# A change to a kernel

A Trainium2 kernel in raw Bass. Each change is traced through the code before it is run; then its result is given, and at the end why.

## The inputs

From the reference program:

~~~python
kernel_name = 'mk_decoder_postln_d2_seqx_r8_4d0361'
~~~

The reference program's inputs, by name, type and shape:

~~~text
x: float32 [4, 256, 128]
ctx_1024: float32 [4, 256, 128]
L0_attn_Wq: float32 [128, 1024]
L0_attn_bq: float32 [1024]
L0_attn_Wk: float32 [128, 1024]
L0_attn_bk: float32 [1024]
L0_attn_Wv: float32 [128, 1024]
L0_attn_bv: float32 [1024]
L0_attn_Wo: float32 [1024, 128]
L0_attn_bo: float32 [128]
L0_xattn_Wq: float32 [128, 1024]
L0_xattn_Wkv: float32 [128, 2048]
L0_xattn_Wo: float32 [1024, 128]
L0_xattn_null_kv: float32 [2, 64]
L0_xattn_q_scale: float32 [64]
L0_xattn_k_scale: float32 [64]
L0_xattn_ln_in_g: float32 [128]
L0_xattn_ln_in_b: float32 [128]
L0_xattn_ln_ctx_g: float32 [128]
L0_xattn_ln_ctx_b: float32 [128]
L0_xattn_ln_out_g: float32 [128]
L0_xattn_ln_out_b: float32 [128]
L0_ffn_ln1_g: float32 [128]
L0_ffn_ln1_b: float32 [128]
L0_ffn_ln2_g: float32 [128]
L0_ffn_ln2_b: float32 [128]
L0_ffn_Wq: float32 [128, 128]
L0_ffn_bq: float32 [128]
L0_ffn_Wk: float32 [128, 128]
L0_ffn_bk: float32 [128]
L0_ffn_Wv: float32 [128, 128]
L0_ffn_bv: float32 [128]
L0_ffn_Wp: float32 [128, 128]
L0_ffn_bp: float32 [128]
L0_ffn_gate_W: float32 [128, 8]
L0_ffn_gate_b: float32 [8]
L0_ffn_exp_W1: float32 [8, 128, 512]
L0_ffn_exp_b1: float32 [8, 512]
L0_ffn_exp_W2: float32 [8, 512, 128]
L0_ffn_exp_b2: float32 [8, 128]
L1_attn_Wq: float32 [128, 128]
L1_attn_bq: float32 [128]
L1_attn_Wk: float32 [128, 128]
L1_attn_bk: float32 [128]
L1_attn_Wv: float32 [128, 128]
L1_attn_bv: float32 [128]
L1_ffn_w1_w: float32 [512, 128]
L1_ffn_w1_s: float32 [512]
L1_ffn_w2_w: float32 [512, 128]
L1_ffn_w2_s: float32 [512]
L1_ffn_h1_w: float32 [512, 512]
L1_ffn_h1_s: float32 [512]
L1_ffn_h2_w: float32 [512, 512]
L1_ffn_h2_s: float32 [512]
L1_ffn_w3_w: float32 [128, 512]
L1_ffn_w3_s: float32 [128]
~~~

## The kernel

This version passes the check below. Parts that the changes do not touch are left out, as marked.

~~~python
from contextlib import ExitStack
import concourse.bass as bass
from concourse import mybir
F32 = mybir.dt.float32
BF16 = mybir.dt.bfloat16
I32 = mybir.dt.int32
U32 = mybir.dt.uint32
ALU = mybir.AluOpType
ACT = mybir.ActivationFunctionType
AX = mybir.AxisListType
B, S, D = 4, 256, 128
P = 128
NC = B * S // P
CB = S // P
H, A = 16, 64
PAIRS = H // 2
HD = D // H
# ... lines 18 to 20 left out
NORM_EPS = 1e-12
# ... lines 22 to 34 left out
class Chain:
    def __init__(self, eng, sem, base=0):
        self.eng, self.sem, self.base, self.n = eng, sem, base, 0
    def done(self, ins):
        self.n += 1
        ins.then_inc(self.sem, 1)
    def step(self, ins):
        self.done(ins)
        self.eng.wait_ge(self.sem, self.base + self.n)
def decoder(nc, t, upto=99):
    ctx = ExitStack()
    with ctx:
        wide = ctx.enter_context(ExitStack())
        scope = [ctx]
        def sb(name, shape, dt=F32):
            return scope[0].enter_context(nc.sbuf_tensor(name, shape, dt))
        def sem(name):
            return ctx.enter_context(nc.semaphore(name))
        RING = 4
        ring = ctx.enter_context(nc.psum_tensor("ring", [P, RING, 512], F32))
        ptb = ctx.enter_context(nc.psum_tensor("ptb", [P, CB, 512], F32))
        obank = ctx.enter_context(nc.psum_tensor("obank", [P, 512], F32))
        misc = ctx.enter_context(nc.psum_tensor("misc", [P, 512], F32))
        x_res = sb("x_res", [P, NC, D])
        ctx_tok = sb("ctx_tok", [P, NC, D])
        cols = sb("cols", [P, NCOLS])
        rows = sb("rows", [P, NROWS])
        ident = sb("ident", [P, P])
# ... lines 63 to 69 left out
        def col(name, i=0, lo=0, hi=P):
            o = COLS[name][0] + i
            return cols[lo:hi, o:o + 1]
        def row(name):
            o, w = ROWS[name]
            return rows[:, o:o + w]
        def rowb(name, n):
            return row(name).unsqueeze(1).broadcast_to([P, n, ROWS[name][1]])
        st = sb("st", [P, NC, 6])
        mv = sb("mv", [P, NC, 2])
        veps = sb("veps", [P, NC])
        rstd = sb("rstd", [P, NC])
        xn_all = sb("xn_all", [P, NC * P])
        hat = sb("hat", [P, NC, D])
        y = sb("y", [P, CB, D])
        y2 = sb("y2", [P, CB, D])
        scrap = sb("scrap", [P, 1])
        scope[0] = wide
        A_wq, A_wk, A_wv = sb("A_wq", [P, H * A]), sb("A_wk", [P, H * A]), sb("A_wv", [P, H * A])
        A_wo = sb("A_wo", [P, PAIRS, D])
        B_wq, B_wkv = sb("B_wq", [P, H * A]), sb("B_wkv", [P, 2 * H * A])
        B_wo = sb("B_wo", [P, PAIRS, D])
        xTa, cn_all = sb("xTa", [P, NC * P]), sb("cn_all", [P, NC * P])
        vtok = [sb(f"vtok{i}", [P, CB, H * A]) for i in range(2)]
        ktok = [sb(f"ktok{i}", [P, CB, H * A]) for i in range(2)]
        ksq = sb("ksq", [P, CB * H, A])
        kss, krn = sb("kss", [P, CB * H]), sb("krn", [P, CB * H])
        qT = [sb(f"qT{i}", [P, S]) for i in range(2)]
        qT_all = [sb(f"qT_all{i}", [P, PAIRS, S]) for i in range(2)]
        qsq = sb("qsq", [P, PAIRS, S])
        kz = [sb(f"kz{i}", [P, 2, S]) for i in range(2)]
        probs = [sb(f"probs{i}", [P, CB, 2, S]) for i in range(4)]
        probsT = [sb(f"probsT{i}", [P, 2, CB, S]) for i in range(2)]
        oT = [sb(f"oT{i}", [P, PAIRS, S]) for i in range(2)]
        ssn = sb("ssn", [P, 2, 8 * PAIRS])
        rqt = sb("rqt", [P, 4 * PAIRS])
        def stats(n):
            return sb(n, [P, 2, PAIRS, CB, 2])
        negmax, sums, rsum, prq, nrq, snr, mins, pn, pnarg = map(
            stats, ["negmax", "sums", "rsum", "prq", "nrq", "snr", "mins", "pn", "pnarg"])
        pnt, pnT = sb("pnt", [P, CB, H]), sb("pnT", [H, S])
        nqk, wnull, blk = sb("nqk", [P, 1]), sb("wnull", [P, H]), sb("blk", [P, 2])
        nvz, nvwo = sb("nvz", [P, PAIRS, H]), sb("nvwo", [H, D])
        nkr, nks = sb("nkr", [P, A]), sb("nks", [P, 1])
        wtmp = ksq[:, 0:H, :]
# ... lines 115 to 117 left out
        loadA, loadC, loadX = sem("loadA"), sem("loadC"), sem("loadX")
        loadW = {n: sem("load_" + n) for n in ("A_wq", "A_wk", "A_wv", "A_wo", "B_wq", "B_wkv", "B_wo")}
        def ln_stats(ch, src, n):
            for i in range(n):
                ins = nc.vector.bn_stats(st[:, i, :], src(i))
            ch.step(ins)
            for i in range(n):
                ins = nc.vector.bn_aggr(mv[:, i, :], st[:, i, :])
            return ins
        def ln_power(ch, n):
            ch.step(nc.gpsimd.tensor_tensor(veps[:, 0:n], mv[:, 0:n, 1], const[:, 1, 0:n], ALU.add))
            return nc.gpsimd.tensor_tensor(rstd[:, 0:n], veps[:, 0:n], half[:, 0:n], ALU.pow)
        TL = 3
        NP = 2 * B * PAIRS
# ... lines 132 to 148 stand in the diff
            else:
                extras[s0 + 17].append(("X", b, 0))
                dve_extras[s0 + 15].append(("xnorm", b))
                dve_extras[s0 + 16].append(("xhat", b))
            for c in range(CB):
                extras[s0 + 12 + c].append(("out", bb, c))
            dve_extras[s0 + 14].append(("apply", bb))
            if cross:
# ... lines 157 to 169 stand in the diff
                misc_at["pair", s] = len(misc_at)
# ... lines 171 to 185 stand in the diff
        var_ready, rstd_ready = sem("var_ready"), sem("rstd_ready")
        xhat_ready, c_hat_ready = sem("xhat_ready"), sem("c_hat_ready")
        cstat, crstd, chat = sem("cstat"), sem("crstd"), sem("chat")
        null_ss, null_pow, null_ready, consts_ready = sem("null_ss"), sem("null_pow"), sem("null_ready"), sem("consts_ready")
        wide_dve, wide_pool = sem("wide_dve"), sem("wide_pool")
        def ln_rstd(pool, ch, n):
            pool.wait_ge(var_ready, n + 1)
            ch.step(nc.gpsimd.tensor_tensor(lve[:, :], lmv[:, n % 2, :, 1], const[:, 1, 0:CB], ALU.add))
            nc.gpsimd.tensor_tensor(lrs[:, n % 2, :], lve[:, :], half[:, 0:CB], ALU.pow).then_inc(rstd_ready, 1)
            return n + 1
# ... lines 196 to 204 stand in the diff
                for dst, src in [(C_wq, "C_wq"), (C_wk, "C_wk"), (C_wv, "C_wv"), (C_wp, "C_wp"), (M_gw, "M_gw"), (M_b2, "M_b2")]:
# ... lines 206 to 219 stand in the diff
                        act.wait_ge(o_done, g + 1)
                        if bb >= 2 and q == 0:
                            act.wait_ge(misc_done, misc_at["out", bb - 2, CB - 1] + 1)
                        if bb < B:
                            nc.scalar.activation(oT[bb % 2][:, q, :], obank[:, 0:S], ACT.Identity, bias=col("A_bv", q)).then_inc(o_free, 1)
                        else:
                            nc.scalar.copy(oT[bb % 2][:, q, :], obank[:, 0:S]).then_inc(o_free, 1)
                    if s < NP:
                        q = s % PAIRS
                        act.wait_ge(misc_done, misc_at["pair", s] + 1)
                        if s >= 2:
                            act.wait_ge(ring_done, ring_at["S", s - 2, 1] + 1)
                        lo, hi = slice(0, A), slice(A, P)
                        if s < B * PAIRS:
                            nc.scalar.activation(qT[s % 2][:, :], misc[:, 0:S], ACT.Identity, bias=col("A_bq", q), scale=-float(A) ** -0.5)
                            nc.scalar.activation(kz[s % 2][lo, 0, :], misc[lo, S:2 * S], ACT.Identity, bias=col("A_bk", q, 0, A))
                            ins = nc.scalar.activation(kz[s % 2][hi, 1, :], misc[hi, S:2 * S], ACT.Identity, bias=col("A_bk", q, A, P))
                        else:
# ... lines 238 to 243 stand in the diff
                        i = bb % 2
                        act.wait_ge(max_ready, g + 1)
                        if g >= 4:
                            act.wait_ge(pt_done, g - 3)
                        if bb >= B:
                            nc.scalar.activation(pn[:, i, q, :, :], pnarg[:, i, q, :, :], ACT.Exp)
                        for c in range(CB):
                            for h in range(2):
                                ins = nc.scalar.activation(
                                    probs[g % 4][:, c, h, :], ring[:, ring_at["S", g, c] % RING, h * S:(h + 1) * S], ACT.Exp,
# ... lines 254 to 265 stand in the diff
                            nc.scalar.copy(vtok[b % 2][:, c, hf * 512:(hf + 1) * 512], src).then_inc(ring_free, 1)
                        elif kind == "K":
                            if b >= 1 and r == 0:
                                act.wait_ge(ksum_ready, b)
                            if b >= 2 and r == 0:
                                act.wait_ge(misc_done, misc_at["pair", PAIRS * (B + b - 1) - 1] + 1)
                            nc.scalar.activation(ksq[:, c * H + hf * 8:c * H + hf * 8 + 8, :].rearrange("p h a -> p (h a)"), src, ACT.Square)
# ... lines 273 to 290 stand in the diff
                    n = ring_at[key]
                    if n >= RING:
                        pe.wait_ge(ring_free, n - RING + 1)
                    return ring[:, n % RING, :]
# ... lines 295 to 307 stand in the diff
                            ins = nc.tensor.matmul(misc[:, S:2 * S], A_wk[:, q * P:(q + 1) * P], xb, start=True, stop=True)
                        else:
                            if q == 0:
                                pe.wait_ge(khat_ready, bb - B + 1)
                            for c in range(CB):
                                ins = nc.tensor.transpose(misc[:, c * P:(c + 1) * P], ktok[bb % 2][:, c, q * P:(q + 1) * P], ident[:, :])
                        ins.then_inc(misc_done, 1)
                    if 1 <= s <= NP:
                        g = s - 1
                        bb, q = g // PAIRS, g % PAIRS
                        pe.wait_ge(misc_free, misc_at["pair", g] + 1)
                        qs = qT[g % 2][:, :] if bb < B else qT_all[bb % 2][:, q, :]
# ... lines 320 to 387 stand in the diff
                                ins = nc.tensor.transpose(misc[0:H, c * P:(c + 1) * P], pnt[:, c, :], ident[:, :])
                            ins.then_inc(misc_done, 1)
                        elif kind == "out":
                            c = r
                            misc_bank(e)
                            pe.wait_ge(loadW["A_wo" if b < B else "B_wo"], 16)
                            pe.wait_ge(o_free, PAIRS * (b + 1))
# ... lines 395 to 402 left out
                        elif kind in ("X", "CX"):
# ... lines 404 to 407 left out
                            ins.then_inc(misc_done, 1)
                        elif kind == "C":
                            misc_bank(e)
                            pe.wait_ge(chat, 4 * b + 4)
                            for i in range(4):
                                ins = nc.tensor.transpose(misc[:, i * P:(i + 1) * P], hat[:, 4 * b + i, :], ident[:, :])
                            ins.then_inc(misc_done, 1)
                        elif kind == "NV":
                            misc_bank(e)
                            pe.wait_ge(consts_ready, 3)
                            pe.wait_ge(loadW["B_wo"], 16)
# ... lines 419 to 424 stand in the diff
                dve.wait_ge(loadC, 16)
                nc.vector.tensor_scalar(cols[:, 0:PAIRS], cols[:, 0:PAIRS], -float(A) ** -0.5, None, ALU.mult).then_inc(consts_ready, 1)
                for i in range(2):
                    ins = nc.vector.memset(kz[i][:, :, :], 0.0)
                ins.then_inc(consts_ready, 1)
# ... lines 430 to 449 stand in the diff
                    for c in range(CB):
                        ins = nc.vector.bn_stats(lst[:, c, :], src[:, c, :])
                    ch.step(ins)
                    for c in range(CB):
                        ins = nc.vector.bn_aggr(lmv[:, i, c, :], lst[:, c, :])
                    ins.then_inc(var_ready, 1)
                    lns[0] += 1
                def ln_end(dst, src):
                    i = (lns[0] - 1) % 2
                    dve.wait_ge(rstd_ready, lns[0])
                    for c in range(CB):
                        ins = nc.vector.tensor_scalar(dst[:, c, :], src[:, c, :], lmv[:, i, c, 0:1], lrs[:, i, c:c + 1], ALU.subtract, ALU.mult)
                    return ins
                for s in range(STEPS):
# ... lines 464 to 470 left out
                    if 2 <= s <= NP + 1:
                        g = s - 2
                        bb, q = g // PAIRS, g % PAIRS
# ... lines 474 to 483 left out
                    if 1 <= s <= NP:
                        g = s - 1
                        bb, q = g // PAIRS, g % PAIRS
# ... lines 487 to 496 left out
                        if bb >= B:
                            if q == 0:
                                dve.wait_ge(rq_ready, bb - B + 1)
                            ch.step(ins)
                            ch.step(nc.vector.tensor_tensor(mins[:, i, q, :, :], mins[:, i, q, :, :], nulls(bb - B, q), ALU.min))
# ... lines 502 to 552 stand in the diff
                            if b < B:
                                nc.vector.tensor_tensor(y[:, r, :], misc[:, 0:D], x_res[:, CB * b + r, :], ALU.add).then_inc(misc_free, 1)
                            else:
                                nc.vector.tensor_copy(y[:, r, :], misc[:, 0:D]).then_inc(misc_free, 1)
                            if r == CB - 1:
                                dve.wait_ge(misc_free, misc_at[e] + 1)
                                ln_begin(y)
                        elif kind in ("X", "CX"):
                            gain, bias = ("B_in_g", "B_in_b") if kind == "X" else ("C_ln1_g", "C_ln1_b")
                            dve.wait_ge(misc_done, misc_at[e] + 1)
                            nc.vector.tensor_scalar(xn_all[:, b * S:(b + 1) * S], misc[:, 0:S], col(gain), col(bias), ALU.mult,
                                                    ALU.add).then_inc(misc_free, 1)
                        elif kind == "C":
                            dve.wait_ge(misc_done, misc_at[e] + 1)
                            nc.vector.tensor_scalar(cn_all[:, b * 512:(b + 1) * 512], misc[:, :], col("B_ctx_g"), col("B_ctx_b"), ALU.mult,
                                                    ALU.add).then_inc(misc_free, 1)
# ... lines 569 to 574 stand in the diff
                pool.wait_ge(cst, 1)
                nc.gpsimd.affine_select(out=ident[:, :], in_=ident[:, :], compare_op=ALU.not_equal, fill=1.0,
                                        base=0, pattern=[[-1, P]], channel_multiplier=1).then_inc(cst, 1)
                for k, value in enumerate(CONSTS):
                    nc.gpsimd.memset(const[:, k, :], value).then_inc(cst, 1)
                pool.wait_ge(cst, 2 + len(CONSTS))
                ch = Chain(pool, wide_pool)
                pool.wait_ge(cstat, 1)
                ln_power(ch, NC).then_inc(crstd, 1)
                pool.wait_ge(null_ss, 1)
                nc.gpsimd.tensor_tensor(nks[:, :], nks[:, :], half[:, 0:1], ALU.pow).then_inc(null_pow, 1)
# ... lines 586 to 588 left out
                nc.gpsimd.affine_select(out=hmask[:, :], in_=hmask[:, :], compare_op=ALU.is_ge, fill=0.0,
                                        base=HD - 1, pattern=[[HD, H]], channel_multiplier=-1)
                ch.step(nc.gpsimd.memset(causal[:, :], 0.0))
                nc.gpsimd.affine_select(out=causal[:, :], in_=causal[:, :], compare_op=ALU.is_ge, fill=MASKED,
                                        base=0, pattern=[[-1, P]], channel_multiplier=1)
# ... lines 594 to 599 stand in the diff
                            nc.gpsimd.tensor_tensor(krn[:, :], kss[:, :], half[:, 0:CB * H], ALU.pow).then_inc(krn_ready, 1)
                        elif kind == "qsum":
                            def flat(x):
                                return x[:, b % 2, :, :, :].rearrange("p a c h -> p (a c h)")
                            pool.wait_ge(qsum_ready, b + 1)
                            ch.step(nc.gpsimd.tensor_tensor(rqt[:, :], rqt[:, :], half[:, 0:4 * PAIRS], ALU.pow))
                            nc.gpsimd.tensor_tensor(flat(prq), rqt[:, :], const[:, 2, 0:4 * PAIRS], ALU.mult)
# ... lines 607 to 615 stand in the diff
        if upto > 1:
            G = 4
            NG = H // G
            NGR = B * NG
            CT = 2
# ... lines 621 to 624 left out
            loadF = sem("loadF")
# ... lines 626 to 650 left out
            for b in range(B):
                s0 = NG * b
# ... lines 653 to 664 left out
            with nc.Block() as block:
# ... lines 666 to 675 left out
                def _(pe):
                    pe.wait_ge(loadN, 96)
                    for s in range(FIRST, CSTEPS):
# ... lines 679 to 722 left out
                        for e in c_extras[s]:
# ... lines 724 to 726 left out
                            xb = xn_all[:, b * S:(b + 1) * S]
# ... lines 728 to 795 left out
                def _(dve):
                    ch = Chain(dve, c_dve_steps)
                    for s in range(FIRST, CSTEPS):
# ... lines 799 to 809 left out
                        for u, (heads, c) in enumerate(tiles):
# ... lines 811 to 816 left out
                            if CT <= s < NGR + CT:
# ... lines 818 to 822 left out
                                src = ptb[:, n % 2, :].rearrange("p (h q) -> p h q", q=P)
# ... lines 824 to 846 left out
                        for e in c_extras[s]:
# ... lines 848 to 850 left out
                            xb = x_res[:, CB * b:CB * b + CB, :]
# ... lines 852 to 953 left out
            with nc.Block() as block:
                @block.tensor
                def _(pe):
# ... lines 957 to 961 left out
                    for step in ORDER:
                        for f in before[step]:
# ... lines 964 to 968 left out
                            bank = xbank(f)
# ... lines 970 to 1026 left out
                        elif kind in ("hid1", "hid2"):
                            hf = u
                            w, src = (F_h1, f_a) if kind == "hid1" else (F_h2, f_b)
                            if i == 0:
                                pe.wait_ge(t_ring_free, t_ring_at[kind, hf, 0])
                            bank = t_bank((kind, hf, i))
# ... lines 1033 to 1094 left out
                def _(dve):
# ... lines 1096 to 1137 left out
                    def mix(hf):
# ... lines 1139 to 1144 left out
                        ss = ssum[:, i0:i1, :]
# ... lines 1146 to 1160 left out
                    for step in ORDER:
                        for f in before[step]:
                            kind, hf, i = f
                            xh = x_res[:, HT * hf:HT * hf + HT, :]
                            if f in x_at:
# ... lines 1166 to 1169 left out
                                bank = xbank(f)
# ... lines 1171 to 1295 left out
~~~

## The check

Each version is built for the chip and then run in the instruction-level simulator with its race detector on. The run must end, and the outputs must be finite and agree with the reference within bounds. A version can fail by a data race, a semaphore race, a deadlock, NaN or inf, wrong values, a read of memory that it has not written, or a refusal by the build. The simulator fills memory that was never written with NaN and refuses most reads of bytes that still belong to an earlier tile.

## Change 1, to the kernel above

~~~diff
--- before.py
+++ after.py
@@ -132,17 +132,18 @@
         STEPS = NP + 2 * TL + 8
         extras = {s: [] for s in range(STEPS)}
         dve_extras = {s: [] for s in range(STEPS)}
+        ssq_at = {}
         for bb in range(2 * B):
             s0, b, cross = PAIRS * bb, bb % B, bb >= B
             for r in range(4):
-                extras[s0 + r].append(("V", bb, r))
+                extras[s0 - 4 + r if bb else r].append(("V", bb, r))
                 if cross:
                     extras[s0 - 8 + r].append(("K", b, r))
-                    extras[s0 - 6 + r].append(("Q", b, r))
+                    extras[s0 - 7 + r].append(("Q", b, r))
+                    ssq_at[s0 - 5 + r] = (b, r)
             if cross:
                 dve_extras[s0 - 4].append(("ksum", b))
                 dve_extras[s0 - 2].append(("khat", b))
-                extras[s0 - 2].append(("ssq", b, 0))
                 dve_extras[s0 - 1].append(("qsum", b))
                 dve_extras[s0 + 10].append(("pnt", b))
                 extras[s0 + 11].append(("pnT", b, 0))
@@ -157,13 +158,16 @@
                 dve_extras[s0 + 15].append(("apply2", b))
                 dve_extras[s0 + 16].append(("cnorm", b))
                 dve_extras[s0 + 17].append(("chat", b))
-                extras[s0 + 17].append(("CX", b, 0))
-        extras[3].append(("C", 0, 0))
-        extras[4].append(("C", 1, 0))
-        extras[6].append(("NV", 0, 0))
-        dve_extras[5].append(("null_key", 0))
-        for s in range(STEPS):
-            extras[s].sort(key=lambda e: e[0] not in "VKQ")
+                extras[s0 + 18].append(("CX", b, 0))
+        dve_extras[5].append(("ctx_norm", 0))
+        dve_extras[6].append(("ctx_hat", 0))
+        extras[8].append(("C", 0, 0))
+        extras[9].append(("C", 1, 0))
+        dve_extras[8].append(("null_value", 0))
+        dve_extras[9].append(("null_key", 0))
+        extras[10].append(("NV", 0, 0))
+        misc_extras = {s: [e for e in extras[s] if e[0] not in ("V", "K", "Q")] for s in extras}
+        ring_extras = {s: [e for e in extras[s] if e[0] in ("V", "K", "Q")] for s in extras}
         ring_at, misc_at = {}, {}
         for s in range(STEPS):
             if s < NP:
@@ -171,15 +175,17 @@
             if 1 <= s <= NP:
                 for c in range(CB):
                     ring_at["S", s - 1, c] = len(ring_at)
-            for e in extras[s]:
-                at = ring_at if e[0] in ("V", "K", "Q") else misc_at
-                at[e] = len(at)
+            for e in misc_extras[s]:
+                misc_at[e] = len(misc_at)
+            for e in ring_extras[s]:
+                ring_at[e] = len(ring_at)
         def nulls(b, q):
             o = 4 * PAIRS + 4 * q
             return ssn[:, b % 2, o:o + 4].rearrange("p (c h) -> p c h", c=CB)
         cst, ring_done, ring_free = sem("cst"), sem("ring_done"), sem("ring_free")
         misc_done, misc_free = sem("misc_done"), sem("misc_free")
-        max_ready, norm_done = sem("max_ready"), sem("norm_done")
+        max_ready, norm_done, ssn_ready = sem("max_ready"), sem("norm_done"), sem("ssn_ready")
+        load_first = sem("load_first")
         pt_done, pt_free, o_done, o_free = sem("pt_done"), sem("pt_free"), sem("o_done"), sem("o_free")
         khat_ready, ksum_ready, krn_ready = sem("khat_ready"), sem("ksum_ready"), sem("krn_ready")
         qsum_ready, rq_ready, pnt_ready = sem("qsum_ready"), sem("rq_ready"), sem("pnt_ready")
@@ -196,9 +202,11 @@
         with nc.Block() as block:
             @block.sync
             def _(sp):
-                sp.dma_start(A_wq[:, :], t["A_wq"]).then_inc(loadW["A_wq"], 16)
-                sp.dma_start(xTa[:, :].rearrange("p (b s) -> p b s", b=B), t["xT"].rearrange("b p s -> p b s")).then_inc(loadX, 16)
+                sp.dma_start(xTa[:, 0:S], t["xT"][0]).then_inc(load_first, 16)
+                sp.dma_start(A_wq[:, 0:2 * P], t["A_wq"][:, 0:2 * P]).then_inc(load_first, 16)
+                sp.dma_start(A_wq[:, 2 * P:], t["A_wq"][:, 2 * P:]).then_inc(loadW["A_wq"], 16)
                 sp.dma_start(A_wv[:, :], t["A_wv"]).then_inc(loadW["A_wv"], 16)
+                sp.dma_start(xTa[:, S:].rearrange("p (b s) -> p b s", b=B - 1), t["xT"][1:B].rearrange("b p s -> p b s")).then_inc(loadX, 16)
                 sp.dma_start(x_res[:, :, :], t["x"].rearrange("(j p) d -> p j d", p=P)).then_inc(loadA, 16)
                 sp.dma_start(A_wo[:, :, :], t["A_wo"].rearrange("(a p) d -> p a d", p=P)).then_inc(loadW["A_wo"], 16)
                 sp.dma_start(B_wkv[:, :], t["B_wkv"]).then_inc(loadW["B_wkv"], 16)
@@ -206,14 +214,19 @@
                     sp.dma_start(dst[:, :], t[src]).then_inc(loadN, 16)
             @block.scalar
             def _(act):
+                act.dma_start(A_wk[:, 0:2 * P], t["A_wk"][:, 0:2 * P]).then_inc(load_first, 16)
                 act.dma_start(cols[:, :], t["cols"]).then_inc(loadC, 16)
-                act.dma_start(A_wk[:, :], t["A_wk"]).then_inc(loadW["A_wk"], 16)
+                act.dma_start(A_wk[:, 2 * P:], t["A_wk"][:, 2 * P:]).then_inc(loadW["A_wk"], 16)
                 act.dma_start(ctx_tok[:, :, :], t["ctx"].rearrange("(j p) d -> p j d", p=P)).then_inc(loadA, 16)
                 act.dma_start(rows[:, :], t["rows"].partition_broadcast(P)).then_inc(loadA, 16)
                 act.dma_start(B_wo[:, :, :], t["B_wo"].rearrange("(a p) d -> p a d", p=P)).then_inc(loadW["B_wo"], 16)
                 act.dma_start(B_wq[:, :], t["B_wq"]).then_inc(loadW["B_wq"], 16)
                 act.wait_ge(consts_ready, 2)
                 for s in range(STEPS):
+                    if s - 1 in ssq_at and ssq_at[s - 1][1] == 3:
+                        b = ssq_at[s - 1][0]
+                        act.wait_ge(o_done, s - TL - 1)
+                        nc.scalar.copy(ssn[:, b % 2, :], obank[:, S:S + 8 * PAIRS]).then_inc(ssn_ready, 1)
                     if TL + 2 <= s < NP + TL + 2:
                         g = s - TL - 2
                         bb, q = g // PAIRS, g % PAIRS
@@ -238,6 +251,10 @@
                             nc.scalar.copy(kz[s % 2][lo, 0, :], misc[lo, 0:S])
                             ins = nc.scalar.copy(kz[s % 2][hi, 1, :], misc[hi, 0:S])
                         ins.then_inc(misc_free, 1)
+                    for e in misc_extras[s]:
+                        if e[0] == "pnT":
+                            act.wait_ge(misc_done, misc_at[e] + 1)
+                            nc.scalar.copy(pnT[:, :], misc[0:H, 0:S]).then_inc(misc_free, 1)
                     if 1 <= s <= NP:
                         g = s - 1
                         bb, q = g // PAIRS, g % PAIRS
@@ -254,12 +271,11 @@
                                     bias=negmax[:, i, q, c, h:h + 1], scale=-1.0 if bb < B else nrq[:, i, q, c, h:h + 1],
                                     accum_out=sums[:, i, q, c, h:h + 1])
                             ins.then_inc(ring_free, 1)
-                    for e in extras[s]:
+                    for e in ring_extras[s]:
                         kind, b, r = e
-                        if kind in ("V", "K", "Q"):
-                            src = ring[:, ring_at[e] % RING, :]
-                            act.wait_ge(ring_done, ring_at[e] + 1)
-                            c, hf = r // 2, r % 2
+                        src = ring[:, ring_at[e] % RING, :]
+                        act.wait_ge(ring_done, ring_at[e] + 1)
+                        c, hf = r // 2, r % 2
                         if kind == "V":
                             if b >= 2 and r == 0:
                                 act.wait_ge(o_done, PAIRS * (b - 1))
@@ -273,18 +289,12 @@
                             nc.scalar.copy(ktok[b % 2][:, c, hf * 512:(hf + 1) * 512], src).then_inc(ring_free, 1)
                         elif kind == "Q":
                             if b >= 1 and r == 0:
-                                act.wait_ge(misc_done, misc_at["ssq", b - 1, 0] + 1)
+                                act.wait_ge(ssn_ready, b)
                             if b >= 2 and r == 0:
                                 act.wait_ge(ring_done, ring_at["S", PAIRS * (B + b - 1) - 1, 1] + 1)
                             a = src.rearrange("p (a s) -> p a s", a=2)
                             nc.scalar.activation(qsq[:, 2 * r:2 * r + 2, :], a, ACT.Square)
                             nc.scalar.activation(qT_all[b % 2][:, 2 * r:2 * r + 2, :], a, ACT.Copy, scale=nqk[:, 0:1]).then_inc(ring_free, 1)
-                        elif kind == "ssq":
-                            act.wait_ge(misc_done, misc_at[e] + 1)
-                            nc.scalar.copy(ssn[:, b % 2, :], misc[:, 0:8 * PAIRS]).then_inc(misc_free, 1)
-                        elif kind == "pnT":
-                            act.wait_ge(misc_done, misc_at[e] + 1)
-                            nc.scalar.copy(pnT[:, :], misc[0:H, 0:S]).then_inc(misc_free, 1)
             @block.tensor
             def _(pe):
                 def ring_bank(key):
@@ -295,13 +305,16 @@
                 def misc_bank(key):
                     if misc_at[key]:
                         pe.wait_ge(misc_free, misc_at[key])
-                pe.wait_ge(loadX, 16)
-                pe.wait_ge(loadW["A_wq"], 16)
-                pe.wait_ge(loadW["A_wk"], 16)
+                pe.wait_ge(load_first, 48)
                 for s in range(STEPS):
                     if s < NP:
                         bb, q = s // PAIRS, s % PAIRS
                         misc_bank(("pair", s))
+                        if s == 2:
+                            pe.wait_ge(loadW["A_wq"], 16)
+                            pe.wait_ge(loadW["A_wk"], 16)
+                        if s == PAIRS - 4:
+                            pe.wait_ge(loadX, 16)
                         if bb < B:
                             xb = xTa[:, bb * S:(bb + 1) * S]
                             nc.tensor.matmul(misc[:, 0:S], A_wq[:, q * P:(q + 1) * P], xb, start=True, stop=True)
@@ -320,68 +333,9 @@
                         for c in range(CB):
                             nc.tensor.matmul(ring_bank(("S", g, c)), qs[:, c * P:(c + 1) * P], kz[g % 2][:, :, :], start=True,
                                              stop=True).then_inc(ring_done, 1)
-                    if TL <= s < NP + TL:
-                        g = s - TL
-                        pe.wait_ge(norm_done, g + 1)
-                        if g >= 1:
-                            pe.wait_ge(pt_free, g)
-                        for c in range(CB):
-                            for k in range(4):
-                                ins = nc.tensor.transpose(ptb[:, c, k * P:(k + 1) * P],
-                                                          probs[g % 4][:, c, k // 2, (k % 2) * P:(k % 2 + 1) * P], ident[:, :])
-                        ins.then_inc(pt_done, 1)
-                    if TL < s <= NP + TL:
-                        g = s - TL - 1
-                        bb, q = g // PAIRS, g % PAIRS
-                        pe.wait_ge(pt_free, g + 1)
-                        pe.wait_ge(ring_free, ring_at["V", bb, 3] + 1)
-                        if g >= 1:
-                            pe.wait_ge(o_free, g)
-                        for kc in range(CB):
-                            for h in range(2):
-                                ins = nc.tensor.matmul(obank[h * A:(h + 1) * A, 0:S], vtok[bb % 2][:, kc, (2 * q + h) * A:(2 * q + h + 1) * A],
-                                                       probsT[g % 2][:, h, kc, :], start=kc == 0, stop=kc == CB - 1)
-                        ins.then_inc(o_done, 1)
-                    for e in extras[s]:
+                    for e in misc_extras[s]:
                         kind, b, r = e
-                        c, hf = r // 2, r % 2
-                        if kind == "V":
-                            pe.wait_ge(loadW["A_wv" if b < B else "B_wkv"], 16)
-                            j = (b % B) * CB + c
-                            src = (xTa if b < B else cn_all)[:, j * P:(j + 1) * P]
-                            w = A_wv[:, hf * 512:(hf + 1) * 512] if b < B else B_wkv[:, H * A + hf * 512:H * A + (hf + 1) * 512]
-                            nc.tensor.matmul(ring_bank(e), src, w, start=True, stop=True).then_inc(ring_done, 1)
-                        elif kind == "K":
-                            pe.wait_ge(loadW["B_wkv"], 16)
-                            j = b * CB + c
-                            if b == 0:
-                                pe.wait_ge(misc_free, misc_at["C", 1, 0] + 1)
-                            nc.tensor.matmul(ring_bank(e), cn_all[:, j * P:(j + 1) * P], B_wkv[:, hf * 512:(hf + 1) * 512], start=True,
-                                             stop=True).then_inc(ring_done, 1)
-                        elif kind == "Q":
-                            pe.wait_ge(loadW["B_wq"], 16)
-                            pe.wait_ge(misc_free, misc_at["X", b, 0] + 1)
-                            bank = ring_bank(e)
-                            for k in range(2):
-                                p = 2 * r + k
-                                ins = nc.tensor.matmul(bank[:, k * S:(k + 1) * S], B_wq[:, p * P:(p + 1) * P], xn_all[:, b * S:(b + 1) * S],
-                                                       start=True, stop=True)
-                            ins.then_inc(ring_done, 1)
-                        elif kind == "ssq":
-                            misc_bank(e)
-                            pe.wait_ge(ring_free, ring_at["Q", b, 3] + 1)
-                            pe.wait_ge(null_ready, 1)
-                            for p in range(PAIRS):
-                                for c in range(CB):
-                                    o = 4 * p + 2 * c
-                                    nc.tensor.matmul(misc[:, o:o + 2], qsq[:, p, c * P:(c + 1) * P], blk[:, :], start=True, stop=True)
-                            for c in range(CB):
-                                nullc = misc[:, 4 * PAIRS:8 * PAIRS].rearrange("p (a c h) -> p a c h", c=CB, h=2)[:, :, c, :]
-                                j = b * CB + c
-                                ins = nc.tensor.matmul(nullc, xn_all[:, j * P:(j + 1) * P], wnull[:, :].rearrange("p (a h) -> p a h", h=2),
-                                                       start=True, stop=True)
-                            ins.then_inc(misc_done, 1)
-                        elif kind == "pnT":
+                        if kind == "pnT":
                             misc_bank(e)
                             pe.wait_ge(pnt_ready, b + 1)
                             for c in range(CB):
@@ -419,6 +373,70 @@
                             for q in range(PAIRS):
                                 ins = nc.tensor.matmul(misc[0:H, 0:D], nvz[:, q, :], B_wo[:, q, :], start=q == 0, stop=q == PAIRS - 1)
                             ins.then_inc(misc_done, 1)
+                    if TL <= s < NP + TL:
+                        g = s - TL
+                        pe.wait_ge(norm_done, g + 1)
+                        if g == 0:
+                            pe.wait_ge(cst, 2)
+                        else:
+                            pe.wait_ge(pt_free, g)
+                        for c in range(CB):
+                            for k in range(4):
+                                ins = nc.tensor.transpose(ptb[:, c, k * P:(k + 1) * P],
+                                                          probs[g % 4][:, c, k // 2, (k % 2) * P:(k % 2 + 1) * P], ident[:, :])
+                        ins.then_inc(pt_done, 1)
+                    if TL < s <= NP + TL:
+                        g = s - TL - 1
+                        bb, q = g // PAIRS, g % PAIRS
+                        pe.wait_ge(pt_free, g + 1)
+                        pe.wait_ge(ring_free, ring_at["V", bb, 3] + 1)
+                        if g >= 1:
+                            pe.wait_ge(o_free, g)
+                        for kc in range(CB):
+                            for h in range(2):
+                                ins = nc.tensor.matmul(obank[h * A:(h + 1) * A, 0:S], vtok[bb % 2][:, kc, (2 * q + h) * A:(2 * q + h + 1) * A],
+                                                       probsT[g % 2][:, h, kc, :], start=kc == 0, stop=kc == CB - 1)
+                        if s in ssq_at:
+                            b, r = ssq_at[s]
+                            ss = obank[:, S:S + 8 * PAIRS]
+                            pe.wait_ge(ring_free, ring_at["Q", b, r] + 1)
+                            if r == 0:
+                                pe.wait_ge(null_ready, 1)
+                                for c in range(CB):
+                                    nullc = ss[:, 4 * PAIRS:].rearrange("p (a c h) -> p a c h", c=CB, h=2)[:, :, c, :]
+                                    j = b * CB + c
+                                    nc.tensor.matmul(nullc, xn_all[:, j * P:(j + 1) * P], wnull[:, :].rearrange("p (a h) -> p a h", h=2),
+                                                     start=True, stop=True)
+                            for p in (2 * r, 2 * r + 1):
+                                for c in range(CB):
+                                    o = 4 * p + 2 * c
+                                    ins = nc.tensor.matmul(ss[:, o:o + 2], qsq[:, p, c * P:(c + 1) * P], blk[:, :], start=True, stop=True)
+                        ins.then_inc(o_done, 1)
+                    for e in ring_extras[s]:
+                        kind, b, r = e
+                        c, hf = r // 2, r % 2
+                        if kind == "V":
+                            pe.wait_ge(loadW["A_wv" if b < B else "B_wkv"], 16)
+                            j = (b % B) * CB + c
+                            src = (xTa if b < B else cn_all)[:, j * P:(j + 1) * P]
+                            w = A_wv[:, hf * 512:(hf + 1) * 512] if b < B else B_wkv[:, H * A + hf * 512:H * A + (hf + 1) * 512]
+                            nc.tensor.matmul(ring_bank(e), src, w, start=True, stop=True).then_inc(ring_done, 1)
+                        elif kind == "K":
+                            pe.wait_ge(loadW["B_wkv"], 16)
+                            j = b * CB + c
+                            if b == 0:
+                                pe.wait_ge(misc_free, misc_at["C", 1, 0] + 1)
+                            nc.tensor.matmul(ring_bank(e), cn_all[:, j * P:(j + 1) * P], B_wkv[:, hf * 512:(hf + 1) * 512], start=True,
+                                             stop=True).then_inc(ring_done, 1)
+                        elif kind == "Q":
+                            pe.wait_ge(loadW["B_wq"], 16)
+                            pe.wait_ge(misc_free, misc_at["X", b, 0] + 1)
+                            bank = ring_bank(e)
+                            for k in range(2):
+                                p = 2 * r + k
+                                ins = nc.tensor.matmul(bank[:, k * S:(k + 1) * S], B_wq[:, p * P:(p + 1) * P], xn_all[:, b * S:(b + 1) * S],
+                                                       start=True, stop=True)
+                            ins.then_inc(ring_done, 1)
             @block.vector
             def _(dve):
                 ch = Chain(dve, wide_dve)
@@ -430,20 +448,6 @@
                 ch.step(nc.vector.memset(blk[:, :], 0.0))
                 nc.vector.memset(blk[0:A, 0:1], 1.0)
                 nc.vector.memset(blk[A:P, 1:2], 1.0)
-                ch.step(nc.vector.memset(nvz[:, :, :], 0.0))
-                flat = nvz[:, :, :].rearrange("p a h -> p (a h)")
-                n = (PAIRS - 1) * (H + 2) + 1
-                nc.vector.tensor_copy(flat[0:A, 0:n:H + 2], col("B_nv", 0, 0, A).broadcast_to([A, PAIRS]))
-                nc.vector.tensor_copy(flat[A:P, 1:1 + n:H + 2], col("B_nv", 0, A, P).broadcast_to([A, PAIRS])).then_inc(consts_ready, 1)
-                nc.vector.tensor_scalar(col("C_bq"), col("C_bq"), -float(HD) ** -0.5, None, ALU.mult)
-                nc.vector.scalar_tensor_tensor(nqk[:, :], col("B_qs"), -1.0, col("B_ks"), ALU.mult, ALU.mult)
-                dve.wait_ge(loadA, 48)
-                ln_stats(ch, lambda i: ctx_tok[:, i, :], NC).then_inc(cstat, 1)
-                ch.done(nc.vector.tensor_tensor(x_res[:, :, :], x_res[:, :, :], rowb("A_bo", NC), ALU.add))
-                dve.wait_ge(crstd, 1)
-                for i in range(NC):
-                    nc.vector.tensor_scalar(hat[:, i, :], ctx_tok[:, i, :], mv[:, i, 0:1], rstd[:, i:i + 1], ALU.subtract, ALU.mult)\
-                        .then_inc(chat, 1)
                 lns = [0]
                 def ln_begin(src):
                     i = lns[0] % 2
@@ -502,51 +506,7 @@
                             ch.step(nc.vector.tensor_tensor(negmax[:, i, q, :, :], mins[:, i, q, :, :], prq[:, i, q, :, :], ALU.mult))
                             ins = nc.vector.tensor_tensor(pnarg[:, i, q, :, :], negmax[:, i, q, :, :], snr[:, i, q, :, :], ALU.add)
                         ins.then_inc(max_ready, 1)
-                    for e in dve_extras[s]:
-                        kind, b = e
-                        xb = x_res[:, CB * (b % B):CB * (b % B) + CB, :]
-                        k3 = ktok[b % 2][:, :, :].rearrange("p c (h a) -> p (c h) a", a=A)
-                        if kind == "null_key":
-                            ch.step(nc.vector.tensor_tensor(nkr[:, :], row("B_nk"), row("B_nk"), ALU.mult))
-                            ch.step(nc.vector.tensor_reduce(nks[:, :], nkr[:, :], AX.X, ALU.add))
-                            nc.vector.tensor_scalar(nks[:, :], nks[:, :], NORM_EPS ** 2, None, ALU.max).then_inc(null_ss, 1)
-                            dve.wait_ge(null_pow, 1)
-                            dve.wait_ge(loadW["B_wq"], 16)
-                            ch.step(nc.vector.tensor_scalar(nkr[:, :], row("B_nk"), nks[:, 0:1], -1.0, ALU.mult, ALU.mult))
-                            ch.step(nc.vector.tensor_tensor(nkr[:, :], nkr[:, :], row("B_qsr"), ALU.mult))
-                            ch.step(nc.vector.tensor_tensor(nkr[:, :], nkr[:, :], row("B_ksr"), ALU.mult))
-                            ch.step(nc.vector.tensor_tensor(wtmp, B_wq[:, :].rearrange("p (h a) -> p h a", a=A),
-                                                            nkr[:, :].unsqueeze(1).broadcast_to([P, H, A]), ALU.mult))
-                            nc.vector.tensor_reduce(wnull[:, :], wtmp, AX.X, ALU.add).then_inc(null_ready, 1)
-                        elif kind == "ksum":
-                            dve.wait_ge(ring_free, ring_at["K", b, 3] + 1)
-                            ch.step(nc.vector.tensor_reduce(kss[:, :], ksq[:, :, :], AX.X, ALU.add))
-                            nc.vector.tensor_scalar(kss[:, :], kss[:, :], NORM_EPS ** 2, None, ALU.max).then_inc(ksum_ready, 1)
-                        elif kind == "khat":
-                            dve.wait_ge(krn_ready, b + 1)
-                            nc.vector.tensor_tensor(k3, k3, krn[:, :].unsqueeze(2).broadcast_to([P, CB * H, A]), ALU.mult).then_inc(khat_ready, 1)
-                        elif kind == "qsum":
-                            dve.wait_ge(misc_free, misc_at["ssq", b, 0] + 1)
-                            nc.vector.tensor_scalar(rqt[:, :], ssn[:, b % 2, 0:4 * PAIRS], NORM_EPS ** 2, None, ALU.max).then_inc(qsum_ready, 1)
-                        elif kind == "pnt":
-                            nc.vector.tensor_tensor(pnt[:, :, :].rearrange("p c (a h) -> p a c h", h=2), pn[:, b % 2, :, :, :],
-                                                    rsum[:, b % 2, :, :, :], ALU.mult).then_inc(pnt_ready, 1)
-                        elif kind == "apply":
-                            if b < B:
-                                ch.step(ln_end(xb, y))
-                            else:
-                                ch.step(ln_end(y2, y))
-                                ch.step(nc.vector.tensor_tensor(y2[:, :, :], y2[:, :, :], rowb("B_out_g", CB), ALU.mult))
-                                ch.step(nc.vector.tensor_tensor(y2[:, :, :], y2[:, :, :], rowb("B_out_b", CB), ALU.add))
-                                ch.step(nc.vector.tensor_tensor(y[:, :, :], y2[:, :, :], xb, ALU.add))
-                                ln_begin(y)
-                        elif kind == "apply2":
-                            ch.step(ln_end(xb, y))
-                        elif kind in ("xnorm", "cnorm"):
-                            ln_begin(xb)
-                        elif kind in ("xhat", "chat"):
-                            ln_end(y2, xb).then_inc(xhat_ready if kind == "xhat" else c_hat_ready, 1)
-                    for e in extras[s]:
+                    for e in misc_extras[s]:
                         kind, b, r = e
                         if kind == "out":
                             dve.wait_ge(misc_done, misc_at[e] + 1)
@@ -569,6 +529,67 @@
                         elif kind == "NV":
                             dve.wait_ge(misc_done, misc_at[e] + 1)
                             nc.vector.tensor_copy(nvwo[:, :], misc[0:H, 0:D]).then_inc(misc_free, 1)
+                    for e in dve_extras[s]:
+                        kind, b = e
+                        xb = x_res[:, CB * (b % B):CB * (b % B) + CB, :]
+                        k3 = ktok[b % 2][:, :, :].rearrange("p c (h a) -> p (c h) a", a=A)
+                        if kind == "ctx_norm":
+                            dve.wait_ge(loadA, 48)
+                            ln_stats(ch, lambda i: ctx_tok[:, i, :], NC).then_inc(cstat, 1)
+                            ch.step(nc.vector.tensor_tensor(x_res[:, :, :], x_res[:, :, :], rowb("A_bo", NC), ALU.add))
+                        elif kind == "ctx_hat":
+                            dve.wait_ge(crstd, 1)
+                            for i in range(NC):
+                                nc.vector.tensor_scalar(hat[:, i, :], ctx_tok[:, i, :], mv[:, i, 0:1], rstd[:, i:i + 1], ALU.subtract, ALU.mult)\
+                                    .then_inc(chat, 1)
+                        elif kind == "null_value":
+                            ch.step(nc.vector.memset(nvz[:, :, :], 0.0))
+                            flat = nvz[:, :, :].rearrange("p a h -> p (a h)")
+                            n = (PAIRS - 1) * (H + 2) + 1
+                            nc.vector.tensor_copy(flat[0:A, 0:n:H + 2], col("B_nv", 0, 0, A).broadcast_to([A, PAIRS]))
+                            nc.vector.tensor_copy(flat[A:P, 1:1 + n:H + 2], col("B_nv", 0, A, P).broadcast_to([A, PAIRS])).then_inc(consts_ready, 1)
+                            nc.vector.tensor_scalar(col("C_bq"), col("C_bq"), -float(HD) ** -0.5, None, ALU.mult)
+                            nc.vector.scalar_tensor_tensor(nqk[:, :], col("B_qs"), -1.0, col("B_ks"), ALU.mult, ALU.mult)
+                        elif kind == "null_key":
+                            ch.step(nc.vector.tensor_tensor(nkr[:, :], row("B_nk"), row("B_nk"), ALU.mult))
+                            ch.step(nc.vector.tensor_reduce(nks[:, :], nkr[:, :], AX.X, ALU.add))
+                            nc.vector.tensor_scalar(nks[:, :], nks[:, :], NORM_EPS ** 2, None, ALU.max).then_inc(null_ss, 1)
+                            dve.wait_ge(null_pow, 1)
+                            dve.wait_ge(loadW["B_wq"], 16)
+                            ch.step(nc.vector.tensor_scalar(nkr[:, :], row("B_nk"), nks[:, 0:1], -1.0, ALU.mult, ALU.mult))
+                            ch.step(nc.vector.tensor_tensor(nkr[:, :], nkr[:, :], row("B_qsr"), ALU.mult))
+                            ch.step(nc.vector.tensor_tensor(nkr[:, :], nkr[:, :], row("B_ksr"), ALU.mult))
+                            ch.step(nc.vector.tensor_tensor(wtmp, B_wq[:, :].rearrange("p (h a) -> p h a", a=A),
+                                                            nkr[:, :].unsqueeze(1).broadcast_to([P, H, A]), ALU.mult))
+                            nc.vector.tensor_reduce(wnull[:, :], wtmp, AX.X, ALU.add).then_inc(null_ready, 1)
+                        elif kind == "ksum":
+                            dve.wait_ge(ring_free, ring_at["K", b, 3] + 1)
+                            ch.step(nc.vector.tensor_reduce(kss[:, :], ksq[:, :, :], AX.X, ALU.add))
+                            nc.vector.tensor_scalar(kss[:, :], kss[:, :], NORM_EPS ** 2, None, ALU.max).then_inc(ksum_ready, 1)
+                        elif kind == "khat":
+                            dve.wait_ge(krn_ready, b + 1)
+                            nc.vector.tensor_tensor(k3, k3, krn[:, :].unsqueeze(2).broadcast_to([P, CB * H, A]), ALU.mult).then_inc(khat_ready, 1)
+                        elif kind == "qsum":
+                            dve.wait_ge(ssn_ready, b + 1)
+                            nc.vector.tensor_scalar(rqt[:, :], ssn[:, b % 2, 0:4 * PAIRS], NORM_EPS ** 2, None, ALU.max).then_inc(qsum_ready, 1)
+                        elif kind == "pnt":
+                            nc.vector.tensor_tensor(pnt[:, :, :].rearrange("p c (a h) -> p a c h", h=2), pn[:, b % 2, :, :, :],
+                                                    rsum[:, b % 2, :, :, :], ALU.mult).then_inc(pnt_ready, 1)
+                        elif kind == "apply":
+                            if b < B:
+                                ch.step(ln_end(xb, y))
+                            else:
+                                ch.step(ln_end(y2, y))
+                                ch.step(nc.vector.tensor_tensor(y2[:, :, :], y2[:, :, :], rowb("B_out_g", CB), ALU.mult))
+                                ch.step(nc.vector.tensor_tensor(y2[:, :, :], y2[:, :, :], rowb("B_out_b", CB), ALU.add))
+                                ch.step(nc.vector.tensor_tensor(y[:, :, :], y2[:, :, :], xb, ALU.add))
+                                ln_begin(y)
+                        elif kind == "apply2":
+                            ch.step(ln_end(xb, y))
+                        elif kind in ("xnorm", "cnorm"):
+                            ln_begin(xb)
+                        elif kind in ("xhat", "chat"):
+                            ln_end(y2, xb).then_inc(xhat_ready if kind == "xhat" else c_hat_ready, 1)
             @block.gpsimd
             def _(pool):
                 nc.gpsimd.memset(ident[:, :], 0.0).then_inc(cst, 1)
@@ -594,6 +615,9 @@
                 nc.gpsimd.tensor_copy(identb[:, :], ident[:, :])
                 lns = 0
                 for s in range(STEPS):
+                    for kind, b, r in misc_extras[s]:
+                        if kind == "out" and r == CB - 1:
+                            lns = ln_rstd(pool, ch, lns)
                     for kind, b in dve_extras[s]:
                         if kind == "ksum":
                             pool.wait_ge(ksum_ready, b + 1)
@@ -607,9 +631,6 @@
                             ch.step(nc.gpsimd.tensor_tensor(flat(nrq), rqt[:, :], const[:, 3, 0:4 * PAIRS], ALU.mult))
                             nc.gpsimd.tensor_tensor(flat(snr), flat(nrq), ssn[:, b % 2, 4 * PAIRS:], ALU.mult).then_inc(rq_ready, 1)
                         if kind in ("xnorm", "cnorm") or (kind == "apply" and b >= B):
-                            lns = ln_rstd(pool, ch, lns)
-                    for kind, b, r in extras[s]:
-                        if kind == "out" and r == CB - 1:
                             lns = ln_rstd(pool, ch, lns)
         wide.close()
         scope[0] = ctx
~~~

### Trace

1. Hunks, in order.
- Schedule: V moves four steps earlier for bb≥1, Q one earlier, "ssq" becomes `ssq_at`, CX goes to s0+18, C to 8/9, NV to 10. `ctx_norm`, `ctx_hat`, `null_value` and `null_key` enter `dve_extras`.
- `extras` splits into `misc_extras` and `ring_extras`, with the matching numbering. New semaphores are `ssn_ready` and `load_first`.
- SP and ACT loads: xTa, A_wq and A_wk are split.
- ACT: `ssn` copied from `obank[:, S:S+64]`; pnT moves before the exps; Q waits `ssn_ready`.
- PE: staged load waits; misc work before the transposes, ring work last; sums of squares in obank; `cst` wait.
- DVE: setup enters the loop; misc work precedes `dve_extras`; qsum waits `ssn_ready`.
- Pool: "out" LN precedes `dve_extras`.

2. Constants: PAIRS=8, NP=64, TL=3, STEPS=78. The latest new entry is CX for bb=7, at 56+18=74. Earliest indices: bb=1 V at 4..7; bb=4 K at 24..27, Q at 25..28, ssq at 27..30, V at 28..31. All keys exist.

3. Loads. PE waits `load_first` 48, the sum of three DMAs of 16, so all three have landed; the Trainium skill says only the full count means landed. Pairs 0 and 1 read A_wq/A_wk columns 0:256, which are loaded. At s=2 PE waits both remainders. V of batch 0 (steps 0..3) reads xTa 0:256. V of batch 1 starts at step 4, and PE passed `if s == PAIRS - 4: pe.wait_ge(loadX, 16)` earlier in that step. The slices `xTa[:, S:]` and `xT[1:B]` are both 128×3×256. Closed.

4. Ring numbering. At each step `ring_at` takes the two S entries, then `ring_extras`. PE emits S, then ring extras at the end; ACT does exps, then ring extras. Both agree. The most per step is four: step 28 holds S, S, V(4,0), Q(0,3). Can an entry wait on an entry of its own step? Entry n needs n-4 freed, and with at most four per step that belongs to an earlier step. ACT step s-1 frees those after max_ready from DVE step s-1, whose S came from PE step s-1. No cycle.

5. Misc numbering. `misc_at` takes the pair, then `misc_extras`; PE issues in that order, and each user waits for all earlier frees. Residues mod 8: X at 1, CX at 2, pnT at 3, out at 4 and 5; C at 8 and 9, NV at 10. No step has two misc extras. X at s0+17 needs xhat from DVE step s0+16; CX at s0+18 needs chat from s0+17.

6. Does "out" before the transposes hang? At s0+12 PE waits `o_free` for group s0+7. ACT frees it at its step s0+12, needing `o_done` from PE step s0+11. ACT reaches that after its ring extras of step s0+11, which PE has already issued. It closes. For pnT at s0+11, pnt comes from DVE s0+10, and ACT has already freed the pair earlier in its own step.

7. obank sharing: bank and flags. The o group uses columns 0:256, `start=kc == 0`. The sums use 256:320, each `start=True, stop=True`, after the kc=1 matmuls. The Trainium skill's PSUM page says a first_mm clears bits of the whole bank × quadrants, not data. The o accumulation is finished before any sum starts, and the next o group clears only bits of completed sums. No sum accumulates across instructions. Data from r=0 at step 27 therefore survives the o groups at 28, 29 and 30.

8. obank sharing: order. For b=0 the last sums come at PE step 30, group 26; `then_inc(o_done, 1)` sits on the last matmul, giving 27. ACT at s=31 waits `o_done` ≥ 31-3-1=27. It copies 64 columns, then handles g=31-5=26 and increments `o_free`. PE step 31 waits `o_free` ≥ 27 before writing the bank. So the ACT read and the PE write never overlap, nor collide on the bank. Last batch: sums end at 54, copy at 55 with count 51, and g=50 gives 51. Same match.

9. Contents of the sums. r=0 writes null columns 32..63 (8·2·2=32) from xn_all and wnull; X was awaited by Q earlier on PE, and `null_ready` is awaited here. Each r writes p=2r and 2r+1, columns 8r..8r+7, after `ring_free` for Q r, which ACT increments after writing those qsq pairs. All 64 columns are written before the copy. blk is written by DVE long before `null_ready`.

10. Reuse. qsq for b≥1 waits `ssn_ready` ≥ b: Q of b=1 starts at 33, the b=0 copy is at 31. Rewriting `ssn[b%2]` for b+2 at step s0+15 follows the max_ready waits of batch b, which end at ACT step s0+8. vtok: V of bb=2 at step 12 waits `o_done` 8, produced at PE step 11. V of bb=4 at 28 waits 24, produced at 27. o for group 0 at step 4 needs V(0,3), freed in ACT step 3.

11. Removed early waits. ident was formerly reached through the context chain; now `if g == 0: pe.wait_ge(cst, 2)` covers the memset and the affine_select, ahead of every other transpose (C is at step 8). rows: `null_key` at 9 follows loadA at 5. x_res+A_bo at step 5 ends with ch.step, before "out" at 12. nvz: consts_ready reaches 3 at DVE step 8, awaited by NV. nqk, written in DVE step 8, is read by ACT at 25 after max_ready of many later groups. ACT's wait for 2 on consts_ready still follows the cols scaling and the kz memsets.

12. Pool prologue. Pool sits at `null_ss` until DVE step 9. Does DVE need Pool's loop sooner? The first LN begins at 13; `crstd` comes before that wait and `null_pow` right after. ctx_hat at DVE step 6 needs only `crstd`. No cycle. hmask and causal now come later; no other engine's printed line in the wide block reads them. wtmp aliases ksq, finished at DVE step 9; ACT first writes ksq at 24, after later max_ready waits.

13. LN order. DVE now does misc extras, then `dve_extras`; Pool was swapped likewise. Begins: self at s0+13 and s0+15; cross at s0+13, s0+14 and s0+16. Around the join, bb=3 ends at 40 and bb=4 begins at 45. At 39 the list is xnorm(3), then qsum(1), in the same order on both engines. No end is separated from its begin. y2 read by X is drained by DVE's misc_done wait before the next write.

14. qsum at s0-1=31 waits `ssn_ready` 1, from ACT's start of step 31, depending only on PE step 30. rq then arrives before group 32's max at DVE step 33. ksum at 28 follows K(0,3) at 27. khat at 30 precedes the pair at 32.

15. Weighing: no fault was found. The riskiest new access is ACT's read of obank columns 256:320 between PE groups; it closes on `act.wait_ge(o_done, s - TL - 1)` before and `pe.wait_ge(o_free, g)` after. Some DVE lines (464 to 496) are left out, and nothing printed suggests that they depend on the moved items. The forecast is a pass.

Verdict before the run: it passes the check (chance of passing: 83 in 100).

### Result

The version passed the check.

## Why change 1 passed

A near version failed with a data race:

~~~text
RaceCondition: Single-core race (core 0)
READ(ident) without proper synchronization with prior op WRITE(ident) which is Pool instruction #7, but this READ is only synchronized with Pool instructions through #4.
Prior Instruction I-4679 :  PL TensorScalarAffineSelect out=[dt.float32@ident_set:[[128, 128], [1, 128]]] in=[R[Pool_val_1065353216_4680], dt.float32@ident_set:[[128, 128], [1, 128]]] base=0 pattern=[[-1, 128]] channel_multiplier=1 compare_op=AluOpType.not_equal fill_value=nan  update:S[cst]++1
[cut]
~~~

From that version to this one:

~~~diff
--- before.py
+++ after.py
@@ -377,5 +377,7 @@
                         g = s - TL
                         pe.wait_ge(norm_done, g + 1)
-                        if g >= 1:
+                        if g == 0:
+                            pe.wait_ge(cst, 2)
+                        else:
                             pe.wait_ge(pt_free, g)
                         for c in range(CB):
~~~

The easiest place to break is the first read of `ident` by the tensor engine. Before the change, the vector stream held `dve.wait_ge(crstd, 1)` ahead of its step loop. Pool reaches the `crstd` increment only after `pool.wait_ge(cst, 2 + len(CONSTS))`, so the later `norm_done` also ordered the `affine_select` that writes `ident` before the transposes of `probs`. The change moves that wait into `ctx_hat`, at step 6, while the first transposes run at step TL = 3. From then on `norm_done` for group 0 no longer orders that `affine_select`.

The near version has only `if g >= 1: pe.wait_ge(pt_free, g)` there. Its message reports a READ of `ident` unordered against Pool instruction #7, a `TensorScalarAffineSelect` that updates `cst`. The printed part does not name the reader; it is likely the first transpose of `probs`.

The passing version adds `if g == 0: pe.wait_ge(cst, 2)`. The memset gives the first increment; the `affine_select`, issued after `pool.wait_ge(cst, 1)`, gives the next. Later transposes follow this wait on the same engine. The rule comes from the message and the code, and agrees with the Trainium skill's overview: engines run in parallel and are ordered only through semaphores.

On a chip. No chip run of this version is shown, and a pass in the simulator leaves that open.

The trace in hindsight. The forecast was right. Step 11 decided it: it saw that `ident` had been reached through the context chain and closed the loss on `pe.wait_ge(cst, 2)`, the line whose absence made the near version fail. Step 15 ranked the shared `obank` as riskier; its counts hold on recount (27 at step 31, 51 at step 55). No step that the result rests on is found false; only step 1 is inexact, since `null_key` already stood in `dve_extras`, at step 5, and merely moves to step 9. The pass settles, for the simulator, the doubts about the shared bank, the ring and misc order, and the LN order. Step 15 left open the lines not printed in the vector loop, and step 12 spoke only of printed lines for `hmask` and `causal`.

To carry over. When setup work with its wait is moved from before a loop to a later step, list every buffer that the wait ordered indirectly for other engines, and check that each first reader is still ordered after the write, by its own wait or through another one.
